# A change to a kernel

A Trainium2 kernel in raw Bass. Each change is traced through the code before it is run; then its result is given, and at the end why.

## The inputs

From the reference program:

~~~python
kernel_name = 'mk_decoder_postln_d1_seqx_r4_5ae26f'
~~~

The reference program's inputs, by name, type and shape:

~~~text
x: float32 [16, 112, 256]
ctx_768: float32 [16, 375, 192]
L0_attn_Wq: float32 [256, 256]
L0_attn_Wk: float32 [256, 64]
L0_attn_Wv: float32 [256, 64]
L0_attn_Wo: float32 [256, 256]
L0_xattn_Wq: float32 [256, 1024]
L0_xattn_Wk: float32 [192, 1024]
L0_xattn_Wv: float32 [192, 1024]
L0_xattn_Wout: float32 [1024, 256]
L0_xattn_bout: float32 [256]
L0_ffn_W1: float32 [1024, 256]
L0_ffn_b1: float32 [1024]
L0_ffn_W2: float32 [256, 1024]
L0_ffn_b2: float32 [256]
~~~

## The kernel

This version passes the check below. Parts that the changes do not touch are left out, as marked.

~~~python
from contextlib import ExitStack
import concourse.bass as bass
from concourse import mybir
F32 = mybir.dt.float32
F16 = mybir.dt.float16
ALU = mybir.AluOpType
ACT = mybir.ActivationFunctionType
AX = mybir.AxisListType
P = 128
NB, T, D = 16, 112, 256
NT = NB * T
NH_S, NG, DH_S = 16, 4, 16
# ... lines 13 to 18 left out
FF = 4 * D
# ... lines 20 to 25 left out
NGRP = -(-NKT // GT)
QB = 256
NQB = NT // QB
QT = QB // P
KC = GT * P
QC = 448
# ... lines 32 to 39 left out
W12 = D * FF // P
# ... lines 41 to 50 left out
def build(nc, xT, x, WA, Wo, ctxT, Wq, Wk, Wv, Wout, bout, W1T, b1, W2T, b2, o_dram, out):
    with ExitStack() as top:
# ... lines 53 to 59 left out
        psum = top.enter_context(nc.psum_tensor("psum", [P, 8, 512], F32))
# ... lines 61 to 63 left out
        KREG = VREG2 + 18528
        VREG = KREG + 2 * NKP * 2
# ... lines 66 to 84 left out
        b2_b = at(CTX + 8192, "b2_b", [P, D], F32)
# ... lines 86 to 90 left out
        wout_hi, wout_lo = [at(VREG + 8192 + i * 4096, n, [P, NH, D], F16) for i, n in enumerate(("wout_hi", "wout_lo"))]
        w_dram = nc.dram_tensor("w_scratch", (NH, P, NW * DH), F16, kind="Internal").ap()
        t_dram = nc.dram_tensor("t_scratch", (4, P, W12), F16, kind="Internal").ap()
        res = at(RING + 12 * 4096, "res", [T, NB, D], F32)
        rows = [at(RING + 11 * 4096 + r * 1024, f"rows{r}", [P, D], F32) for r in range(2)]
        bout_b = at(RING + 11 * 4096 + 2048, "bout_b", [T, D], F32)
        res2 = at(KREG, "res2", [P, NT // P, D], F32)
        o_part = o_dram[:, 0:INNER]
        res_dram = o_dram[:, INNER:INNER + D]
# ... lines 100 to 122 left out
        wo32 = [at(o, f"wo{i}", [P, D], F32) for i, o in enumerate((RING + 11 * 4096 + 3072, RING + 43392))]
# ... lines 124 to 150 left out
        (h_s, h_mx, h_st, h_exp, h_av, h_rd, h_nrm, h_wop, h_add, h_bn) = [
            sem("h_" + n) for n in ("s", "mx", "st", "exp", "av", "rd", "nrm", "wop", "add", "bn")]
# ... lines 153 to 188 left out
        (s_qk, s_kept, s_max, s_sub, s_hi, s_exp, s_cast, s_lo, s_av, s_fold2, s_fold, s_bc, s_den, s_oev, s_od,
         s_init) = [
            sem("b_" + n) for n in ("qk", "kept", "max", "sub", "hi", "exp", "cast", "lo", "av", "fold2", "fold",
# ... lines 192 to 236 left out
        TAIL = NF_ALL - 15
        O_TURN = {3 * i: i for i in range(5)}
        O_PROJECT = {3 * i + 3 + x: (i, range(*w)) for i in range(4) for x, w in enumerate(((0, 3), (3, 6), (6, 8)))}
        NTL, NF = NT // P, FF // P
        FIRST = (0, 4, 8, 12, NTL)
        w1t = w12t[:, 0:W12].rearrange("p (k n) -> p k n", k=2)
        w2t = w12t[:, W12:2 * W12].rearrange("p (k n) -> p k n", k=NF)
        oT_hi = [at(KREG + 14336 + 2048 * r, f"oT_hi{r}", [P, NH, P], F16) for r in range(2)]
        oT_lo = [at(KREG + 18432 + 2048 * r, f"oT_lo{r}", [P, NH, P], F16) for r in range(2)]
        norm2 = [at(o, f"norm2_{r}", [P, D], F32) for r, o in enumerate((QREG, QREG + 1024, RUN, RUN + 1024))]
        h32 = [at(RING + 8192 + 2048 * r, f"h32_{r}", [P, 4 * P], F32) for r in range(3)]
        hT_hi = [at(RING + 14336 + 8192 * r, f"hT_hi{r}", [P, NF, 4 * P], F16) for r in range(2)]
        hT_lo = [at(RING + 30720 + 8192 * r, f"hT_lo{r}", [P, NF, 4 * P], F16) for r in range(2)]
        bn2, bn3 = [at(VREG + 16384 + 352 * i, f"bn{i + 2}", [P, NTL, 6], F32) for i in range(2)]
        mean2, mean3 = [at(VREG + 17088 + 128 * i, f"mean{i + 2}", [P, NTL, 2], F32) for i in range(2)]
        inv2, inv3 = [at(VREG + 17344 + 64 * i, f"inv{i + 2}", [P, NTL], F32) for i in range(2)]
        def bank_of_projection(p):
# ... lines 254 to 263 stand in the diff
            return (FIRST[c + 1] - FIRST[c]) * P
        (t_tr, t_hi, t_lo, t_wp, t_n, t_cp, t_n3, t_add, t_nt, t_yh, t_yl, t_f1, t_ge, t_hh, t_hl, t_f2, t_add2,
         t_bn, t_bn2, t_ag, t_sq, t_ag3, t_sq3, t_out) = [
            sem("t_" + n) for n in ("tr", "hi", "lo", "wp", "n", "cp", "n3", "add", "nt", "yh", "yl", "f1", "ge",
                                    "hh", "hl", "f2", "add2", "bn", "bn2", "ag", "sq", "ag3", "sq3", "out")]
        with nc.Block() as block:
            @block.tensor
            def _(pe):
                def scores(f, more, more_sides, s, qpar):
                    if f >= 2:
                        pe.wait_ge(s_max, more + (f - 1))
                    n, head = f // NGRP, f // NGRP // NQB
                    made = [DONE["q", n, head]] if s == 0 and n >= 2 else []
                    made += [DONE["k", s, head]] if n % NQB == 0 and n > 0 else []
                    if made:
                        pe.wait_ge(s_free, more_sides + max(made))
                    for i in range(tiles_of(s)):
                        keys = slice((s * GT + i) * P, (s * GT + i + 1) * P)
                        for n, (k, q) in enumerate(((k_hi, q_hi), (k_hi, q_lo), (k_lo, q_hi))):
                            mm = pe.matmul(psum[:, 2 * (f % 2) + i // 2, (i % 2) * QB:(i % 2 + 1) * QB],
                                           lhsT=k[:, keys], rhs=q[:, qpar, :], start=(n == 0), stop=(n == 2))
                    mm.then_inc(s_qk, 1)
                def attend(f, more, more_sides):
                    s = f % NGRP
                    if f < LATE:
                        pe.wait_ge(s_lo, more + (f + 1))
                    elif f % 2:
# ... lines 291 to 298 left out
                    for i in range(tiles_of(s)):
# ... lines 300 to 302 left out
                        for t in range(QT):
                            cols = slice(i * QB + t * P, i * QB + (t + 1) * P)
                            out_t = psum[:, 4 + n % 2, t * OW:(t + 1) * OW]
                            pe.matmul(out_t, lhsT=e_hi_f[keys, cols], rhs=v_f[keys, i, 0:OW],
                                      start=(s == 0 and i == 0 and t == 0), stop=False)
                            pe.matmul(out_t[:, 0:DH], lhsT=e_hi_f[keys, cols], rhs=v_f[keys, i, OW:VW],
                                      start=False, stop=False)
                            mm = pe.matmul(out_t, lhsT=e_lo_f[keys, cols], rhs=v_f[keys, i, 0:OW],
# ... lines 311 to 315 left out
                def project_chunk(c):
                    cols = slice(c * QC, (c + 1) * QC)
                    pe.wait_ge(s_xs, c + 1)
                    for j in range(NJ + 1):
# ... lines 320 to 322 left out
                        for n, (k, wt, xt) in splits():
                            mm = pe.matmul(psum[:, j, 0:QC], lhsT=wt[:, k, w], rhs=xt[:, k, cols],
# ... lines 325 to 379 left out
                def project(b):
# ... lines 381 to 383 left out
                    for jj in range(2):
                        mm = pe.matmul(psum[0:T, 5, 0:D], lhsT=attT[:, jj, :], rhs=wo32[jj][:, :],
# ... lines 386 to 466 left out
                def side(n, s, past, number):
# ... lines 468 to 471 left out
                    elif what == "v":
# ... lines 473 to 503 left out
                def o_project(i, heads=range(NH)):
                    p = i // 2
                    if heads[0] == 0:
# ... lines 507 to 510 left out
                        elif i == 6:
                            pe.wait_ge(s_sub, NF_ALL)
                        elif i % 2 == 0 and p >= 4:
                            pe.wait_ge(t_add, p)
                    for h in heads:
                        for n, (o, w) in enumerate(((oT_hi, wout_hi), (oT_hi, wout_lo), (oT_lo, wout_hi))):
                            mm = pe.matmul(psum[:, bank_of_projection(p), (i % 2) * D:(i % 2 + 1) * D],
# ... lines 518 to 521 left out
                def n_transposes(p):
                    pe.wait_ge(t_n, 2 * p + 2)
                    if p:
                        pe.wait_ge(t_yl, p)
                    else:
                        pe.wait_ge(s_oev, NBLK * QT)
                    for r in range(2):
                        for k in range(2):
                            mm = pe.transpose(psum[:, 5, k * 2 * P + r * P:k * 2 * P + (r + 1) * P],
                                              norm2[(2 * p + r) % 4][:, k * P:(k + 1) * P], ident[:, :])
                    mm.then_inc(t_nt, 1)
                def up(c, turns):
                    pe.wait_ge(t_yl, pairs_before(c + 1))
                    n_cols = columns(c)
                    for f in turns:
                        turn = c * NF + f
                        if turn >= 3:
                            pe.wait_ge(t_ge, turn - 2)
                        for n, (k, y) in enumerate([(k, y) for k in range(2) for y in (yT_hi, yT_lo)]):
                            mm = pe.matmul(psum[:, 2 + turn % 3, 0:n_cols], lhsT=w1t[:, k, f * P:(f + 1) * P],
# ... lines 542 to 564 stand in the diff
                    ahead = s + LEAD
                    target, ts = n + ahead // NGRP, ahead % NGRP
                    if target < NBLK:
                        scores(n * NGRP + ahead, past * NQB * NGRP, past * HEAD_SIDES, ts, target % 2)
                    task = side_of(n, s)
                    if task is not None:
                        if task[0] == "t":
                            transposes(n_at, number)
                        elif not behind(n, s):
                            side(n, s, past, number)
                    if n >= 0:
                        if s == 0 and n >= 2:
                            pe.wait_ge(s_oev, n_at * QT - QT)
                        attend(n * NGRP + s, past * NQB * NGRP, past * HEAD_SIDES)
                    if task is not None and behind(n, s):
                        side(n, s, past, number)
                    if s == MAX_S + 2 and -1 <= n < NBLK - 1:
                        spread(n, n_at, number)
                    turn = n * NGRP + s - TAIL
                    if turn in O_PROJECT:
                        o_project(*O_PROJECT[turn])
                    if turn in O_TURN:
                        o_transposes(O_TURN[turn])
                def blocks(first, last, past=0):
                    for n in range(first, last):
# ... lines 590 to 610 left out
                o_transposes(6)
                n_transposes(0)
                o_project(5)
                o_transposes(7)
                n_transposes(1)
                o_project(6)
                for c in range(2):
                    i = 4 * c + 8
                    up(c, range(0, 4))
                    o_transposes(i)
                    o_project(i - 1)
                    up(c, range(4, 8))
                    o_transposes(i + 1)
                    o_project(i)
                    down(2 * c)
                    if c == 0:
# ... lines 627 to 643 stand in the diff
                    s = f % NGRP
                    a.wait_ge(s_qk, f + 1)
                    if f >= SLOTS:
                        a.wait_ge(s_lo, f - SLOTS + 1)
                    elif f == 11:
                        a.wait_ge(l_cp, NB)
                    elif f == 12:
                        a.wait_ge(s_keep, 16)
                    n = cols_of(s)
                    a.activation(ring[:, f % SLOTS, 0:n], pair(f)[:, 0:n], ACT.Copy).then_inc(s_kept, 1)
                def exp_half(f):
                    n = cols_of(f % NGRP)
                    a.wait_ge(s_sub, f + 1)
                    if f >= NEH:
                        a.wait_ge(s_av, f - NEH + 1)
                    a.activation(e_hi[f % NEH][:, 0:n], ring[:, f % SLOTS, 0:n], ACT.Exp,
# ... lines 660 to 666 left out
                def high_half(n, s, number):
# ... lines 668 to 671 left out
                    elif what == "k":
                        cols = slice(index * KC, index * KC + tiles_of(index) * P)
                        dst, src = k_hi[:, cols], psum[:, 7, 0:tiles_of(index) * P]
# ... lines 675 to 697 left out
                def evacuate_chunk(c):
                    cols = slice(c * QC, (c + 1) * QC)
                    for j in range(NJ):
                        a.wait_ge(s_pj, c * 6 + j + 1)
                        a.activation(qs[:, j, cols], psum[:, j, 0:QC], ACT.Copy,
                                     scale=low_rows[:, 0:1]).then_inc(s_ph, 1)
                    a.wait_ge(s_pj, c * 6 + NJ + 1)
                    for g in range(NG):
                        of = slice(g * DPAD, (g + 1) * DPAD)
                        a.activation(kb_hi[of, g, cols], psum[of, NJ, 0:QC], ACT.Copy,
# ... lines 708 to 759 left out
                def second_root(c):
                    of = inv2[:, FIRST[c]:FIRST[c + 1]]
                    a.wait_ge(t_ag, FIRST[c + 1] + 2 * c + 1)
                    a.activation(of, of, ACT.Sqrt).then_inc(t_sq, 1)
                def third_root(c):
                    of = inv3[:, FIRST[c]:FIRST[c + 1]]
                    a.wait_ge(t_ag3, FIRST[c + 1] + 2 * c + 1)
                    a.activation(of, of, ACT.Sqrt).then_inc(t_sq3, 1)
                def n_high(p):
                    a.wait_ge(t_nt, p + 1)
                    a.activation(yT_hi[:, :, 2 * p * P:2 * (p + 1) * P],
                                 psum[:, 5, :].rearrange("p (k t) -> p k t", k=2), ACT.Copy).then_inc(t_yh, 1)
                def gelu(c, turns):
                    n_cols = columns(c)
                    for f in turns:
                        turn = c * NF + f
                        src = psum[:, 2 + turn % 3, 0:n_cols]
                        a.wait_ge(t_f1, turn + 1)
                        if turn >= 3:
                            a.wait_ge(t_hl, turn - 2)
# ... lines 780 to 786 stand in the diff
                a.wait_ge(s_tsave, 32)
                number = 0
                for f, n, s in steps():
                    weights = f + EXP_AHEAD
                    if weights % 2 == 0 and 0 <= weights < NF_ALL:
                        exp_half(weights)
                    if f + LEAD < NF_ALL:
                        keep_scores(f + LEAD)
                    task = side_of(n, s)
                    if task is not None and task[0] != "t" and not behind(n, s):
                        high_half(n, s, number)
                    if 0 <= weights < NF_ALL:
                        exp_full(weights)
                    if task is not None:
                        if behind(n, s):
                            high_half(n, s, number)
# ... lines 803 to 814 left out
                second_root(0)
                o_high(6)
                n_high(0)
                o_high(7)
                n_high(1)
                gelu(0, range(0, 4))
                o_high(8)
                gelu(0, range(4, 8))
                o_high(9)
                second_root(1)
                o_high(10)
                n_high(2)
                n_high(3)
                o_high(11)
                gelu(1, range(0, 4))
                o_high(12)
                gelu(1, range(4, 8))
                o_high(13)
# ... lines 833 to 845 stand in the diff
            def _(v):
                def low_part(dst_hi, dst_lo, src):
                    return v.scalar_tensor_tensor(dst_lo, src, 1 / WSCALE, dst_hi, ALU.mult, ALU.subtract)
                def running_max(f):
                    s = f % NGRP
                    n = cols_of(s)
                    v.wait_ge(s_kept, f + 1)
                    if s == 0:
                        if f:
                            v.wait_ge(s_fold, f // NGRP)
                        ins = v.tensor_copy(run_max[:, :], pair(f))
                    else:
                        v.wait_ge(s_max, f)
                        ins = v.tensor_tensor(run_max[:, 0:n], pair(f)[:, 0:n], run_max[:, 0:n], ALU.max)
                    ins.then_inc(s_max, 1)
                def fold_max(n):
# ... lines 862 to 871 left out
                def subtract(f):
# ... lines 873 to 876 left out
                    v.scalar_tensor_tensor(slot, slot, LIFT, psum[:, 6, 0:QB].unsqueeze(1).broadcast_to([P, t, QB]),
                                           ALU.add, ALU.subtract).then_inc(s_sub, 1)
# ... lines 879 to 884 left out
                def low_weights(f):
# ... lines 886 to 888 left out
                    v.tensor_tensor(e_lo[f % NEL][:, 0:n], ring[:, f % SLOTS, 0:n], e_hi[f % NEH][:, 0:n],
                                    ALU.subtract).then_inc(s_lo_odd, 1)
                def low_half(n, s, halves):
# ... lines 892 to 895 left out
                    elif what == "k":
                        cols = slice(index * KC, index * KC + tiles_of(index) * P)
                        ins = low_part(k_hi[:, cols], k_lo[:, cols], psum[:, 7, 0:tiles_of(index) * P])
# ... lines 899 to 904 left out
                def split_x(c):
                    cols = slice(c * QC, (c + 1) * QC)
                    v.wait_ge(s_x[c], 16)
                    v.tensor_copy(yT_hi[:, :, cols], x32[:, :, cols]).then_inc(s_xh, 1)
                    v.wait_ge(s_xh, c + 1)
                    v.tensor_tensor(yT_lo[:, :, cols], x32[:, :, cols], yT_hi[:, :, cols],
                                    ALU.subtract).then_inc(s_xs, 1)
                def split_weights():
                    v.wait_ge(s_split, 3)
                    for k in range(2):
                        for u in range(2):
                            lo, hi = [t[:, k, 0:WA_V].rearrange("p (m u d) -> p u m d", u=2, d=DH_S)[:, u]
                                      for t in (wa_lo, wa_hi)]
                            v.scalar_tensor_tensor(
                                lo, wa32[:, k, 0:WA_V].rearrange("p (m e) -> p m e", e=DPAD)[:, :, 0:DH_S],
                                WSCALE, hi, ALU.mult, ALU.subtract).then_inc(s_split, 1)
                    v.scalar_tensor_tensor(wa_lo[:, :, WA_V:WA_N], wa32[:, :, WA_V:WA_N], WSCALE,
                                           wa_hi[:, :, WA_V:WA_N], ALU.mult, ALU.subtract).then_inc(s_split, 1)
                def mask():
                    v.wait_ge(s_const, 1)
                    v.tensor_reduce(low_rows[:, :], ident[:, :].rearrange("p (g e) -> p g e", e=DPAD)[:, :, DH_S:DPAD],
                                    AX.XY, ALU.add).then_inc(s_mask, 1)
                    v.wait_ge(s_mask, 1)
                    v.tensor_scalar(low_rows[:, :], low_rows[:, :], 1 / WSCALE, None, ALU.mult).then_inc(s_mask, 1)
                    v.tensor_scalar(neg16[:, :], ident[0:T, 0:T], -1.0, None, ALU.mult).then_inc(s_mask, 1)
                def evacuate_chunk(c):
                    cols = slice(c * QC, (c + 1) * QC)
                    for j in range(NJ):
                        v.wait_ge(s_ph, c * 8 + j + 1)
                        v.scalar_tensor_tensor(qs[:, j, cols], psum[:, j, 0:QC], 1 / WSCALE,
                                               qs[:, j, cols], ALU.mult, ALU.subtract).then_inc(s_pl, 1)
                    for g in range(NG):
                        of = slice(g * DPAD, (g + 1) * DPAD)
                        v.wait_ge(s_ph, c * 8 + NJ + g + 1)
                        v.scalar_tensor_tensor(kb_lo[of, g, cols], psum[of, NJ, 0:QC], 1 / WSCALE,
                                               kb_hi[of, g, cols], ALU.mult, ALU.subtract).then_inc(s_pl, 1)
                    v.wait_ge(s_pj, c * 6 + 6)
                    v.tensor_scalar(vs[:, 0:NB * NG * DPAD].rearrange("t (b g e) -> t b g e", b=NB, g=NG)
                                    [:, c * 4:c * 4 + 4, :, DH_S:DPAD],
                                    psum[0:T, 5, 0:256].rearrange("p (b g d) -> p b g d", b=4, g=NG),
                                    1 / WSCALE, None, ALU.mult).then_inc(s_pl, 1)
# ... lines 946 to 953 left out
                def normalise(b):
# ... lines 955 to 963 left out
                    v.tensor_tensor(attT[:, :, :], out_t[0], rden[:, :, :], ALU.mult).then_inc(h_nrm, 1)
                def residual(b):
                    v.wait_ge(h_wop, b + 1)
                    v.tensor_tensor(res[:, b, :], psum[0:T, 5, 0:D], res[:, b, :], ALU.add).then_inc(h_add, 1)
                    v.wait_ge(h_add, b + 1)
                    v.bn_stats(stats[:, b, :], res[:, b, :]).then_inc(h_bn, 1)
                def statistics(i):
# ... lines 971 to 975 left out
                    v.tensor_scalar(rstd[:, of], meanvar[:, of, 1], LN_EPS, None, ALU.add).then_inc(s_agg, 1)
# ... lines 977 to 981 left out
                def norm(b):
# ... lines 983 to 985 left out
                    v.tensor_scalar(rows[b % 2][0:T, :], res[:, b, :], meanvar[:, b, 0:1], rstd[:, b:b + 1],
                                    ALU.subtract, ALU.mult).then_inc(l_n, 1)
                def norm_low(b):
                    v.wait_ge(l_hi, b + 1)
                    v.tensor_tensor(yT_lo[:, :, batch_tokens(b)],
                                    psum[:, 6, 0:2 * T].rearrange("p (k t) -> p k t", k=2),
                                    yT_hi[:, :, batch_tokens(b)], ALU.subtract).then_inc(l_lo, 1)
                def start_task(b, x):
# ... lines 994 to 997 left out
                    else:
                        n = tiles_of(index) * P
                        cols = slice(index * KC, index * KC + n)
                        ins = low_part(k_hi[:, cols], k_lo[:, cols], psum[:, 7, 0:n])
                    ins.then_inc(st_free, 1)
                def weight_sums(i):
                    v.wait_ge((s_w1, s_w2)[i], 16)
                    for x in range(4):
                        v.tensor_reduce(sum_p[:, 4 * i + x:4 * i + x + 1], (w1_32, w2_32)[i][:, x * WP:(x + 1) * WP],
                                        AX.X, ALU.add, apply_absolute_value=True).then_inc(s_abs, 1)
                def thresholds():
                    v.wait_ge(s_total, 1)
                    v.wait_ge(s_abs, 9)
                    v.tensor_reduce(sum_p[:, 0:2], psum[:, 6, 0:8].rearrange("p (w x) -> p w x", w=2),
                                    AX.X, ALU.add).then_inc(s_t, 1)
                    v.wait_ge(s_t, 1)
                    v.tensor_scalar(scale[:, :], sum_p[:, 0:2], 1.0 / (D * FF), 1e-8,
                                    ALU.mult, ALU.max).then_inc(s_t, 1)
                    v.wait_ge(s_t, 2)
                    v.tensor_scalar(above_of[:, :], scale[:, :], 0.5, None, ALU.mult).then_inc(s_t, 1)
                    v.tensor_scalar(below_of[:, :], scale[:, :], -0.5, None, ALU.mult).then_inc(s_t, 1)
# ... lines 1019 to 1061 left out
                def o_low(i):
                    v.wait_ge(t_hi, i + 1)
                    v.tensor_tensor(oT_lo[i % 2][:, :, :].rearrange("p (c h) t -> p c (h t)", c=2), psum[:, 0:2, :],
                                    oT_hi[i % 2][:, :, :].rearrange("p (c h) t -> p c (h t)", c=2),
                                    ALU.subtract).then_inc(t_lo, 1)
                def first_residual(p):
                    of = res2[:, 2 * p:2 * p + 2, :]
                    v.wait_ge(t_wp, 2 * p + 2)
                    v.scalar_tensor_tensor(of, psum[:, bank_of_projection(p), :].rearrange("p (i d) -> p i d", i=2),
                                           1 / WSCALE, of, ALU.mult, ALU.add).then_inc(t_add, 1)
                    v.wait_ge(t_add, p + 1)
                    for i in (2 * p, 2 * p + 1):
                        v.bn_stats(bn2[:, i, :], res2[:, i, :]).then_inc(t_bn, 1)
                def second_statistics(c):
                    v.wait_ge(t_bn, FIRST[c + 1])
                    for i in tiles(c):
                        v.bn_aggr(mean2[:, i, :], bn2[:, i, :]).then_inc(t_ag, 1)
                    v.wait_ge(t_ag, FIRST[c + 1] + 2 * c)
                    v.tensor_scalar(inv2[:, FIRST[c]:FIRST[c + 1]], mean2[:, FIRST[c]:FIRST[c + 1], 1], LN_EPS, None,
                                    ALU.add).then_inc(t_ag, 1)
                def second_norms(c):
                    of = inv2[:, FIRST[c]:FIRST[c + 1]]
                    v.wait_ge(t_sq, c + 1)
                    v.reciprocal(of, of).then_inc(t_ag, 1)
                    v.wait_ge(t_ag, FIRST[c + 1] + 2 * c + 2)
                    for i in tiles(c):
                        if i >= 4:
                            v.wait_ge(t_nt, (i - 4) // 2 + 1)
                            v.wait_ge(t_cp, i - 3)
                        v.tensor_scalar(norm2[i % 4][:, :], res2[:, i, :], mean2[:, i, 0:1], inv2[:, i:i + 1],
                                        ALU.subtract, ALU.mult).then_inc(t_n, 1)
                def n_low(p):
                    of = slice(2 * p * P, 2 * (p + 1) * P)
                    v.wait_ge(t_yh, p + 1)
                    v.tensor_tensor(yT_lo[:, :, of], psum[:, 5, :].rearrange("p (k t) -> p k t", k=2),
                                    yT_hi[:, :, of], ALU.subtract).then_inc(t_yl, 1)
                def hidden_low(c, turns):
                    n_cols = columns(c)
# ... lines 1100 to 1107 stand in the diff
                    of = res2[:, 2 * p:2 * p + 2, :]
                    v.wait_ge(t_f2, p + 1)
                    v.wait_ge(t_cp, 2 * p + 2)
                    v.tensor_tensor(of, psum[:, bank_of_output(p), :].rearrange("p (i d) -> p i d", i=2), of,
                                    ALU.add).then_inc(t_add2, 1)
# ... lines 1113 to 1131 stand in the diff
                v.wait_ge(s_tsave, 32)
                v.memset(v_main[0][:, :, DH:OW], 1.0).then_inc(s_init, 1)
                v.memset(v_tail[:, :, DH:OW], 1.0).then_inc(s_init, 1)
                number, halves = 0, 0
                for f, n, s in steps():
                    ready = f + SUB_AHEAD
                    if s == 1 and n > 0:
                        invert_sums(n - 1)
                    if s != MAX_S + 2 and 0 <= ready < NF_ALL:
                        subtract(ready)
                    if LATE <= f + LOW_AHEAD < NF_ALL and (f + LOW_AHEAD) % 2:
                        low_weights(f + LOW_AHEAD)
                    task = side_of(n, s)
                    if task is not None and task[0] == "t":
                        rows_max(number)
                    if f + LEAD < NF_ALL:
                        running_max(f + LEAD)
                    if s == MAX_S + 2 and 0 <= ready < NF_ALL:
                        subtract(ready)
# ... lines 1151 to 1162 left out
                    elif f + LEAD in LATE_NORMS:
# ... lines 1164 to 1176 left out
                second_norms(0)
                o_low(6)
                n_low(0)
                first_residual(2)
                o_low(7)
                n_low(1)
# ... lines 1183 to 1185 left out
                second_statistics(1)
                hidden_low(0, range(4, 8))
                o_low(9)
                second_norms(1)
                second_residual(0)
                o_low(10)
                n_low(2)
                first_residual(4)
                second_residual(1)
                n_low(3)
                third_statistics(0)
                o_low(11)
                hidden_low(1, range(0, 4))
                o_low(12)
                first_residual(5)
                second_statistics(2)
# ... lines 1202 to 1228 stand in the diff
                    for i in tiles(c):
                        g.wait_ge(t_n, i + 1)
                        g.tensor_tensor(res2[:, i, :], norm2[i % 4][:, :], b2_b[:, :], ALU.add).then_inc(t_cp, 1)
                def cast(c, turns):
                    n_cols = columns(c)
                    for f in turns:
# ... lines 1235 to 1240 stand in the diff
                                base=0, pattern=[[-1, P]], channel_multiplier=1).then_inc(s_const, 1)
                g.wait_ge(s_const, 1)
                run(g.tensor_copy(ident16[:, :], ident[:, :]))
                g.memset(kb_lo[:, :, :].bitcast(F32), 0.0).then_inc(s_zero, 1)
                g.memset(qs[:, :, NT:NTP], 0.0).then_inc(s_zero, 1)
                g.memset(vs[:, :], 0.0).then_inc(s_zero, 1)
                run(g.memset(ones48[:, :], 0.0))
                g.memset(ones48[:, DH_S:2 * DH_S], 1.0).then_inc(s_prep, 1)
                g.wait_ge(s_prep, 1)
                for c in (7, 11):
                    run(g.memset(wall[64:P, :, c, :], 0.0))
                loaded = [0, 0]
                for i, task in enumerate(tasks):
                    st = stage[i % 2]
                    loaded[i % 2] += 16 * len(task)
                    g.wait_ge(s_stage[i % 2], loaded[i % 2])
                    if i < 3:
                        flat = st[:, :, 0:INNER]
                        run(g.tensor_scalar(flat, flat, WSCALE, 1.0, ALU.mult, ALU.mult))
                        top_rows, rest = [st[:, k, 0:INNER].rearrange("p (h d) -> p h d", h=NH) for k in range(2)]
                    if i == 0:
                        for k, src in enumerate((top_rows, rest)):
                            run(g.tensor_copy(wall[:, :, k, :], src))
                            run(g.tensor_tensor(wall[:, :, 2 + k, :], src, wall[:, :, k, :], ALU.subtract))
                    elif i in (1, 2):
                        c = 4 * i
                        run(g.tensor_copy(wall[:, :, c, :], top_rows))
                        run(g.tensor_tensor(wall[:, :, c + 1, :], top_rows, wall[:, :, c, :], ALU.subtract))
                        run(g.tensor_copy(wall[:, :, c + 2, :], rest))
                        run(g.tensor_tensor(wall[0:64, :, c + 3, :], rest[0:64], wall[0:64, :, c + 2, :],
                                            ALU.subtract))
                    else:
# ... lines 1273 to 1275 left out
                        run(g.tensor_tensor(lo, st[:, 0, 0:CH], hi, ALU.subtract))
                        run(g.tensor_copy(s, st[:, 1, 0:CH]))
                        s_low = ctx_s[64:P, c0:c0 + CH]
                        run(g.tensor_tensor(s_low, st[64:P, 1, 0:CH], s_low, ALU.subtract))
# ... lines 1280 to 1285 left out
                run(g.tensor_scalar(wout32, wout32, WSCALE, 1.0, ALU.mult, ALU.mult))
                run(g.tensor_copy(wsplit[:, 0, :], wout32))
                g.tensor_tensor(wsplit[:, 1, :], wout32, wsplit[:, 0, :], ALU.subtract).then_inc(s_wl, 1)
                g.wait_ge(s_wl, 1)
                g.wait_ge(s_t, 4)
                for i, (w32, temp) in enumerate(((w1_32, t12[:, 1, :]), (w2_32[:, :], below[:, :]))):
                    for x in range(4):
# ... lines 1293 to 1295 left out
                        g.tensor_tensor(t12[:, i, of], t12[:, i, of], temp[:, of], ALU.subtract).then_inc(s_tern, 1)
                        g.wait_ge(s_tern, 4 * i + x + 1)
                g.wait_ge(s_bias, 32)
                for b in range(NB):
                    g.wait_ge(l_n, b + 1)
                    g.tensor_tensor(res[:, b, :], rows[b % 2][0:T, :], bout_b[:, :], ALU.add).then_inc(l_cp, 1)
                g.wait_ge(s_tsave, 32)
                g.memset(v_main[1][:, :, DH:OW], 1.0).then_inc(s_init, 1)
                casts = 0
                for f in range(NF_ALL):
                    n = cols_of(f % NGRP)
                    slot = ring[:, f % SLOTS, 0:n]
                    g.wait_ge(s_exp, f + 1)
                    if f >= NEL:
                        g.wait_ge(s_av, f - NEL + 1)
                    if f % 2:
                        casts += 1
                        g.tensor_copy(e_hi[f % NEH][:, 0:n], slot).then_inc(s_cast, 1)
                        if f >= LATE:
                            continue
                        g.wait_ge(s_cast, casts)
                    g.tensor_tensor(e_lo[f % NEL][:, 0:n], slot, e_hi[f % NEH][:, 0:n],
                                    ALU.subtract).then_inc(s_lo, 1)
# ... lines 1319 to 1325 stand in the diff
                for c in range(NQC):
                    cols = slice(c * QC, (c + 1) * QC)
                    sp.dma_start(x32[:, :, cols], xT[:, cols].rearrange("(k p) t -> p k t", p=P)).then_inc(s_x[c], 16)
                for i, task in enumerate(tasks):
                    if i >= 2:
                        sp.wait_ge(s_staged, i - 1)
                    for dst, src in task:
                        sp.dma_start(dst(stage[i % 2]), src).then_inc(s_stage[i % 2], 16)
                    if i == 1:
                        for g in range(NG):
                            for jj in range(2):
                                row = (2 * g + jj) * DPAD
                                sp.dma_start(wo32[jj][g * DPAD:(g + 1) * DPAD, :],
                                             Wo[row:row + DPAD, :]).then_inc(s_wo, 16)
                        sp.dma_start(res[:, :, :], x.rearrange("(b t) d -> t b d", t=T)).then_inc(s_res, 16)
                        sp.dma_start(bout_b[:, :], bout.unsqueeze(0).broadcast_to([T, D])).then_inc(s_bias, 16)
# ... lines 1342 to 1369 left out
                for n in range(NBLK):
# ... lines 1371 to 1377 left out
                    if (h, qb) == (NH - 1, 1):
# ... lines 1379 to 1382 left out
                            sp.dma_start(w[:, :, :].rearrange("p h n -> p (h n)"), t_dram[2 + i]).then_inc(s_late, 16)
                        sp.dma_start(b2_b[:, :], b2.unsqueeze(0).broadcast_to([P, D])).then_inc(s_b2, 16)
                    if (h, qb) == (NH - 1, NQB - 3):
                        sp.wait_ge(s_free, side_number(NBLK - 2, 0))
                        for i in range(3):
                            load_tile(i)
                        sp.wait_ge(s_qk, NF_ALL)
                        sp.dma_start(res2[:, :, :], res_dram.rearrange("(i p) d -> p i d", p=P)).then_inc(s_back, 16)
                    if n == NBLK - 3:
                        sp.wait_ge(s_lo, LATE)
                        for i in range(3, 6):
                            load_tile(i)
                    if n == NBLK - 2:
                        for i in range(6, 10):
                            load_tile(i)
                for i in range(10, NTL):
                    load_tile(i)
                for p in range(NTL // 2):
                    sp.wait_ge(t_n3, 2 * p + 2)
                    sp.dma_start(out[2 * p * P:2 * (p + 1) * P, :].rearrange("(i p) d -> p i d", p=P),
                                 res2[:, 2 * p:2 * p + 2, :]).then_inc(t_out, 16)
                sp.wait_ge(t_out, NTL // 2 * 16)
def kernel(**inputs):
    import numpy as np
    import concourse.bacc as bacc
    from concourse.bass_utils import run_bass_kernel_spmd
    i = {name: np.asarray(a) for name, a in inputs.items()}
    wq = i["L0_attn_Wq"].reshape(D, NG, NJ, DH_S).transpose(0, 2, 1, 3)
    wk = i["L0_attn_Wk"].reshape(D, NG, DH_S)
    pad = DPAD - DH_S
    wq = np.pad(wq, ((0, 0), (0, 0), (0, 0), (0, pad))).reshape(D, NJ * P)
    wk = np.pad(wk, ((0, 0), (0, 0), (0, pad))).reshape(D, P)
    laid = {
        "xT": i["x"].reshape(NT, D).T, "x": i["x"].reshape(NT, D),
        "WA": np.concatenate([wq, wk, i["L0_attn_Wv"]], axis=1), "Wo": i["L0_attn_Wo"],
        "ctxT": i["ctx_768"].reshape(NKEY, CD).T,
        "Wq": i["L0_xattn_Wq"], "Wk": i["L0_xattn_Wk"], "Wv": i["L0_xattn_Wv"],
# ... lines 1420 to 1428 left out
    out = nc.dram_tensor("out_dram", (NT, D), F32, kind="ExternalOutput").ap()
    build(nc, **args, o_dram=o_dram, out=out)
    r = run_bass_kernel_spmd(nc, [arrays], core_ids=[0])
    return r.results[0]["out_dram"].reshape(NB, T, D)
~~~

## The check

Each version is built for the chip and then run in the instruction-level simulator with its race detector on. The run must end, and the outputs must be finite and agree with the reference within bounds. A version can fail by a data race, a semaphore race, a deadlock, NaN or inf, wrong values, a read of memory that it has not written, or a refusal by the build. The simulator fills memory that was never written with NaN and refuses most reads of bytes that still belong to an earlier tile.

## Change 1, to the kernel above

~~~diff
--- before.py
+++ after.py
@@ -254,10 +254,16 @@
             return (7, 3, 2)[p] if p < 3 else 6
         def bank_of_output(p):
             return 6 if p == 5 else 7
+        def output_of(i):
+            return psum[:, 5, 0:D] if i == NTL - 1 else psum[:, bank_of_output(i // 2), i % 2 * D:(i % 2 + 1) * D]
         def chunk_of(i):
             return i // 4
         def tiles(c):
             return range(FIRST[c], FIRST[c + 1])
+        def cast_number(c, f):
+            return c * NF // 2 + (f + 1 if c == 2 else f // 2 + 1) + (NF // 2 if c > 2 else 0)
+        def cast_by_pool(c, f):
+            return f % 2 == 1 or c == 2
         def pairs_before(c):
             return FIRST[c] // 2
         def columns(c):
@@ -542,23 +548,25 @@
                                            rhs=y[:, k, FIRST[c] * P:FIRST[c] * P + n_cols],
                                            start=(n == 0), stop=(n == 3))
                         mm.then_inc(t_f1, 1)
-                def down(p):
+                def down(p, tiles_of_pair=(0, 1)):
                     c = chunk_of(2 * p)
                     if p == 0:
                         pe.wait_ge(t_add, 3)
                     elif p == 5:
                         pe.wait_ge(t_add, 7)
-                    else:
-                        pe.wait_ge(t_add2, 5 if p == 6 else p)
-                    for r in range(2):
+                    elif p == 6:
+                        pe.wait_ge(t_add2, 5)
+                    elif tiles_of_pair[0] == 0:
+                        pe.wait_ge(t_add2, p)
+                    for r in tiles_of_pair:
                         cols = slice((2 * p + r - FIRST[c]) * P, (2 * p + r - FIRST[c] + 1) * P)
                         for n, (f, y) in enumerate([(f, y) for f in range(NF) for y in (hT_hi, hT_lo)]):
                             if r == 0 and y is hT_hi:
                                 pe.wait_ge(t_hl, c * NF + f + 1)
-                            mm = pe.matmul(psum[:, bank_of_output(p), r * D:(r + 1) * D],
-                                           lhsT=y[c % 2][:, f, cols], rhs=w2t[:, f, :],
+                            mm = pe.matmul(output_of(2 * p + r), lhsT=y[c % 2][:, f, cols], rhs=w2t[:, f, :],
                                            start=(n == 0), stop=(n == 2 * NF - 1))
-                    mm.then_inc(t_f2, 1)
+                        if r == 1 or p == 6:
+                            mm.then_inc(t_f2, 1)
                 def step(n, s, past=0):
                     n_at = n + past * NQB
                     number = side_number(n, s) + past * HEAD_SIDES
@@ -627,17 +635,23 @@
                         o_transposes(i + 2)
                     n_transposes(2 * c + 2)
                     o_project(i + 1)
-                    down(2 * c + 1)
-                    n_transposes(2 * c + 3)
                     if c == 0:
+                        down(1)
+                        n_transposes(3)
                         o_transposes(i + 3)
                         o_project(i + 2)
+                    else:
+                        down(3, (0,))
+                        n_transposes(5)
+                        down(3, (1,))
                 up(2, range(0, 4))
                 n_transposes(6)
                 up(2, range(4, 8))
-                up(3, range(0, 8))
-                for p in range(4, 7):
-                    down(p)
+                up(3, range(0, 6))
+                down(4)
+                up(3, range(6, 8))
+                down(5)
+                down(6)
             @block.scalar
             def _(a):
                 def keep_scores(f):
@@ -780,7 +794,7 @@
                         ins = a.activation(h32[turn % 3][:, 0:n_cols], src, ACT.Gelu, bias=b1s[:, f:f + 1])
                         if f == 0 and c >= 2:
                             a.wait_ge(t_f2, pairs_before(c - 1))
-                        if f % 2 == 0:
+                        if not cast_by_pool(c, f):
                             ins = a.activation(hT_hi[c % 2][:, f, 0:n_cols], src, ACT.Gelu, bias=b1s[:, f:f + 1])
                         ins.then_inc(t_ge, 1)
                 self_attention()
@@ -833,13 +847,13 @@
                 second_root(2)
                 third_root(0)
                 n_high(4)
+                second_root(3)
                 n_high(5)
-                second_root(3)
-                third_root(1)
                 gelu(2, range(0, 4))
                 n_high(6)
                 gelu(2, range(4, 8))
                 gelu(3, range(0, 8))
+                third_root(1)
                 third_root(2)
                 third_root(3)
             @block.vector
@@ -1100,8 +1114,8 @@
                     for f in turns:
                         turn = c * NF + f
                         v.wait_ge(t_ge, turn + 1)
-                        if f % 2:
-                            v.wait_ge(t_hh, turn // 2 + 1)
+                        if cast_by_pool(c, f):
+                            v.wait_ge(t_hh, cast_number(c, f))
                         v.tensor_tensor(hT_lo[c % 2][:, f, 0:n_cols], h32[turn % 3][:, 0:n_cols],
                                         hT_hi[c % 2][:, f, 0:n_cols], ALU.subtract).then_inc(t_hl, 1)
                 def second_residual(p):
@@ -1113,19 +1127,26 @@
                     v.wait_ge(t_add2, p + 1)
                     for i in (2 * p, 2 * p + 1):
                         v.bn_stats(bn3[:, i, :], res2[:, i, :]).then_inc(t_bn2, 1)
+                def last_residual(i):
+                    v.wait_ge(t_f2, i - 5)
+                    v.wait_ge(t_cp, i + 1)
+                    v.tensor_tensor(res2[:, i, :], output_of(i), res2[:, i, :], ALU.add).then_inc(t_add2, 1)
+                    v.wait_ge(t_add2, i - 5)
+                    v.bn_stats(bn3[:, i, :], res2[:, i, :]).then_inc(t_bn2, 1)
                 def third_statistics(c):
-                    v.wait_ge(t_bn2, FIRST[c + 1])
                     for i in tiles(c):
+                        v.wait_ge(t_bn2, i + 1)
                         v.bn_aggr(mean3[:, i, :], bn3[:, i, :]).then_inc(t_ag3, 1)
                     v.wait_ge(t_ag3, FIRST[c + 1] + 2 * c)
                     v.tensor_scalar(inv3[:, FIRST[c]:FIRST[c + 1]], mean3[:, FIRST[c]:FIRST[c + 1], 1], LN_EPS, None,
                                     ALU.add).then_inc(t_ag3, 1)
-                def third_norms(c):
+                def third_inverse(c):
                     of = inv3[:, FIRST[c]:FIRST[c + 1]]
                     v.wait_ge(t_sq3, c + 1)
                     v.reciprocal(of, of).then_inc(t_ag3, 1)
-                    v.wait_ge(t_ag3, FIRST[c + 1] + 2 * c + 2)
-                    for i in tiles(c):
+                def last_norms():
+                    v.wait_ge(t_ag3, NTL + 8)
+                    for i in tiles(3):
                         v.tensor_scalar(res2[:, i, :], res2[:, i, :], mean3[:, i, 0:1], inv3[:, i:i + 1],
                                         ALU.subtract, ALU.mult).then_inc(t_n3, 1)
                 self_attention()
@@ -1202,27 +1223,29 @@
                 hidden_low(1, range(4, 8))
                 o_low(13)
                 second_norms(2)
-                third_norms(0)
+                third_inverse(0)
                 second_residual(2)
                 n_low(4)
                 first_residual(6)
                 second_statistics(3)
+                second_norms(3)
+                n_low(5)
                 second_residual(3)
-                n_low(5)
                 third_statistics(1)
-                second_norms(3)
-                third_norms(1)
                 hidden_low(2, range(0, 4))
                 n_low(6)
                 hidden_low(2, range(4, 8))
                 hidden_low(3, range(0, 8))
                 second_residual(4)
+                third_inverse(1)
                 second_residual(5)
                 third_statistics(2)
-                second_residual(6)
-                third_norms(2)
+                third_inverse(2)
+                for i in tiles(3):
+                    last_residual(i)
                 third_statistics(3)
-                third_norms(3)
+                third_inverse(3)
+                last_norms()
             @block.gpsimd
             def _(g):
                 def keep(c):
@@ -1235,6 +1258,11 @@
                         turn = c * NF + f
                         g.wait_ge(t_ge, turn + 1)
                         g.tensor_copy(hT_hi[c % 2][:, f, 0:n_cols], h32[turn % 3][:, 0:n_cols]).then_inc(t_hh, 1)
+                def third_norms(c):
+                    g.wait_ge(t_ag3, FIRST[c + 1] + 2 * c + 2)
+                    for i in tiles(c):
+                        g.tensor_scalar(res2[:, i, :], res2[:, i, :], mean3[:, i, 0:1], inv3[:, i:i + 1],
+                                        ALU.subtract, ALU.mult).then_inc(t_n3, 1)
                 run = chain(g, s_g)
                 run(g.memset(ident[:, :], 0.0))
                 g.affine_select(out=ident[:, :], in_=ident[:, :], compare_op=ALU.not_equal, fill=1.0,
@@ -1319,7 +1347,14 @@
                 g.wait_ge(s_b2, 16)
                 for c in range(4):
                     keep(c)
-                    cast(c, (1, 3, 5, 7))
+                    if c < 2:
+                        cast(c, (1, 3, 5, 7))
+                    elif c == 2:
+                        third_norms(0)
+                cast(2, range(NF))
+                cast(3, (1, 3, 5, 7))
+                third_norms(1)
+                third_norms(2)
             @block.sync
             def _(sp):
                 sp.dma_start(wa32[:, :, :], WA.rearrange("(k p) n -> p k n", p=P)).then_inc(s_wa, 16)
~~~

### Trace

1. Hunks in order.
   - Helpers: `output_of` (tile 13 to bank 5), `cast_number`, `cast_by_pool`.
   - `down`: may run one tile; `t_f2` is raised per tile for p == 6.
   - PE order: `down(3)` is split around `n_transposes(5)`; `up(3)` is split around `down(4)`.
   - ACT: `hT_hi` of chunk 2 is no longer written there; `second_root(3)` moves earlier and `third_root(1)` later.
   - DVE: `hidden_low` waits on `t_hh` through `cast_number`; `last_residual`, `third_inverse` and `last_norms` are new; the order changes.
   - Pool: gains `third_norms` (res2, mean3, inv3, `t_n3`), and its tail order changes.
   - SP is unchanged.

2. Sizes: NT = 1792, so NTL = 14, NF = 8, FIRST = (0, 4, 8, 12, 14). Chunks 0 to 2 have 512 columns and chunk 3 has 256. Pairs are 0 to 6.

3. Do the cast counts agree? Pool raises `t_hh` 4 times for c = 0, 4 for c = 1, 8 for c = 2 and 4 for c = 3. `cast_number(1, 7)` = 4 + 3 + 1 = 8. `cast_number(2, 0)` = 8 + 1 = 9, and `cast_number(2, 7)` = 16. `cast_number(3, 1)` = 12 + 1 + 4 = 17, and f = 7 gives 20. Each matches Pool's order `cast(2, range(NF))`, `cast(3, (1, 3, 5, 7))`.

4. For c = 2 and f = 0, ACT emits the h32 activation, then `a.wait_ge(t_f2, pairs_before(c - 1))`, and `t_ge` rides on the activation before that wait. Can Pool then overwrite `hT_hi[0]` while down(0) or down(1) still reads it? The activation waits `t_f1` at 17, raised by a matmul of `up(2)`, which stands after `down(3, (1,))` on PE. The Trainium skill's TensorE page states that matmuls start and complete in program order, so down(0) and down(1) have finished. The same argument covers buffer 1 for chunk 3.

5. Bank 5 for tile 13: does down(6) overwrite transposes still being read? Its last readers are `n_high(6)` and `n_low(6)`. `up(3)` waits `t_yl` at `pairs_before(4)` = 7, which `n_low(6)` raises after `t_yh`. down(6) follows on PE, so the bank is free. Tile 12 uses bank 7, freed by `t_add2` at 5. down(4) also uses bank 7 and waits `t_add2` at 4. down(5) uses bank 6 and waits `t_add` at 7, raised by `first_residual(6)`.

6. `t_f2` counts: pairs 0 to 5 raise it to 6; down(3, (0,)) raises nothing and its second half raises it to 4. down(6) raises 7 and 8. `last_residual(12)` waits 7 and (13) waits 8. `t_add2` is 6 before them, then 7 and 8, matching `i - 5`. `t_cp` at 13 and 14 comes from keep(3).

7. `t_ag3` counts: statistics(0) gives 5, inverse(0) 6, statistics(1) waits 10 and ends at 11, inverse(1) 12, statistics(2) waits 16 and ends at 17, inverse(2) 18, statistics(3) waits 20 and ends at 21, inverse(3) 22. The roots wait 5, 11, 17 and 21; Pool waits 6, 12 and 18; `last_norms` waits NTL + 8 = 22. All agree, and all increments are DVE's.

8. Can the new order deadlock?
   - `n_transposes(5)` needs `t_n` 12 and `t_yl` 5. `second_norms(2)` needs `t_nt` 4 and `t_cp` 8; `n_low(4)` needs `n_high(4)`, which precedes `second_root(3)` on ACT.
   - `second_root(3)` waits 14 + 6 + 1 = 21, reached by `second_statistics(3)` after `first_residual(6)`. That needs `t_wp` 14 from `o_project(13)`, ahead of `down(3, (0,))` on PE.
   - `second_norms(3)` needs `t_nt` 5 and `t_cp` 10. keep(2) gives the latter, before Pool's third_norms(0).
   - third_norms(0) needs only inverse(0), ahead of the DVE work that needs keep(3).
   - In the PE tail, down(4) needs `t_hl` 24 and `t_add2` 4; `up(3, range(6, 8))` needs only gelu turns. No cycle appears.

9. Are Pool's operands legal? `g.tensor_scalar` reads res2, mean3 and inv3 and writes res2, all SBUF; no PSUM is touched. The statistics behind `t_ag3` already waited on `t_bn2`, so the bn_stats reads of those tiles are over.

10. Who raises `t_n3` now? Pool's `third_norms(0)`, `(1)` and `(2)` raise it 12 times for tiles 0 to 11, and DVE's `last_norms` raises it twice for tiles 12 and 13. Before the change all 14 came from DVE in tile order. SP still runs `sp.wait_ge(t_n3, 2 * p + 2)` and then sends `res2[:, 2 * p:2 * p + 2, :]`.

11. Is DVE's pair ordered after Pool's twelve? `last_norms` waits only `t_ag3` at 22. Behind that on DVE stand `third_inverse(3)` on `t_sq3` (ACT), `last_residual` on `t_f2` (PE) and `t_cp` (Pool's keep(3), which precedes `cast(2)`), and `t_hh` from `cast(3)`. The `third_norms(1)` and `(2)` instructions come after all of those on Pool, and nothing on DVE, ACT or PE waits on them. So both orders are allowed.

12. A concrete interleaving: Pool is delayed after tile 9, with `t_n3` at 10. DVE has passed `third_inverse(2)` and runs on through tiles 12 and 13, raising `t_n3` to 12. SP's wait for p = 5, value 12, passes and the DMA reads res2 tiles 10 and 11 while Pool still has to read and write them. The same holds at value 10 for p = 4 if Pool is at 8. The last wait, 14, needs both sources, so any ambiguous wait is an earlier one. In the likely timing Pool may well finish first, since DVE has the tail of down(6) to wait for; the values would then be right, but the wait is still one that different increments can meet.

13. Weighing: counts, banks and the wait graph close. The fault is `t_n3` incremented by two engines with no order between them, under intermediate waits. It is structural, so a detector that examines which increments can satisfy a wait should report it whatever the timing. The data race on res2 between Pool and the output DMA is its consequence and ranks second. The forecast is a semaphore race on `t_n3`.

Verdict before the run: it fails with a semaphore race (chance of passing: 7 in 100).

### Result

The version failed with a semaphore race.

~~~text
SemaphoreRace: DVE (I-35626) increments semaphore 188:t_n3 from 12 to 13 and is not ordered after SP (I-38842)'s wait for it >= 6, which can be met by Pool (I-38588) (incremented it to 5), Pool (I-38589) (incremented it to 6) and also by Pool (I-38588) (incremented it to 5) and this update: on hardware the wait may pass after either.
~~~

## Trying a fix

Step 11 found it: DVE's `last_norms` raises `t_n3` from 12 to 13, unordered against Pool's increments to 5 and 6, which SP's wait for 6 counts. Waiting on DVE for Pool's twelve, `FIRST[3]`, supplies that order and keeps the Pool norms.

~~~diff
--- before.py
+++ after.py
@@ -1147,4 +1147,5 @@
                 def last_norms():
                     v.wait_ge(t_ag3, NTL + 8)
+                    v.wait_ge(t_n3, FIRST[3])
                     for i in tiles(3):
                         v.tensor_scalar(res2[:, i, :], res2[:, i, :], mean3[:, i, 0:1], inv3[:, i:i + 1],
~~~

DVE's two increments now follow all twelve of Pool's, so every SP wait up to 12 counts Pool's alone, and 14 needs both of DVE's. Pool's last norms need only `t_ag3` at 18, from `third_inverse(2)`, which stands earlier on DVE, so no cycle forms. The other semaphores of the tail have one incrementing engine each. A data race first shown by the final transfers remains possible but unlikely. Chance of passing: 93 in 100.

The patched version passed the check.

The pass confirms that DVE's pair on `t_n3` now follows Pool's twelve; the patched version was not run on a chip. The patch cures the fault and gives up the overlap of DVE's last norms with Pool's `third_norms(1)` and `(2)`. The forecast's "need only `t_ag3` at 18" is too narrow: those norms also stand behind `cast(3, (1, 3, 5, 7))` on Pool, whose `t_ge` waits DVE's earlier `hidden_low(3, range(0, 8))` already needed. No cycle follows.

## Why change 1 failed

An increment that a wait for at least a count did not count is safe when it is ordered after that wait, or after the increments that the wait counted. The message applies this rule. Before the change, all 14 increments of `t_n3` were DVE's, in tile order, so each later one followed those that SP's wait counted.

A chip could be harmed too. The Trainium skill's architecture page makes the engines independent processors that synchronise only through semaphores, so a lagging Pool lets the output DMA read `res2` too early. How often that would occur is not run.

The trace in hindsight. Steps 10 to 12 decided it and hold: two engines on `t_n3`, then the check that nothing orders `last_norms` after `third_norms(1)` and `(2)`. Step 12 worked p = 4 and 5, where the message reports p = 2; the mechanism is the same. Its remark that Pool may well finish first held in the simulated run, where DVE's first increment came after all twelve of Pool's, so the detector reported an order that was allowed and not one that occurred. The timing on a chip is not run. The early read of `res2` that step 13 ranks second has the same cause, and the patched version closes it too. Its pass agrees with the trace's closed counts, banks and wait graph, in the simulator.

To carry over. When part of a loop that increments a counting semaphore moves to another engine, check for each intermediate wait whether an increment of the other engine could supply its count while it is ordered neither after that wait nor after the increments that the wait is meant to count.
